# A change to a kernel

A Trainium2 kernel in Tile for eight cores. Each change is traced through the code before it is run; then its result is given, and at the end why.

## The inputs

From the reference program:

~~~python
kernel_name = 'mk_adaln_d1_jaxref_r8_9aa6c8'
~~~

The reference program's inputs, by name, type and shape, before any split over the cores:

~~~text
L0_attn_u: bfloat16 [4, 512, 256]
L0_attn_W_in: bfloat16 [4640, 256]
L0_attn_conv_w: bfloat16 [4352, 1, 4]
L0_attn_conv_b: bfloat16 [4352]
L0_attn_z_bias: bfloat16 [256]
L0_attn_D: bfloat16 [32]
L0_attn_W_out: bfloat16 [256, 256]
L0_ffn_W1: bfloat16 [1024, 256]
L0_ffn_W2: bfloat16 [256, 1024]
L0_ffn_W3: bfloat16 [1024, 256]
L0_c: bfloat16 [4, 256]
L0_wmod: bfloat16 [256, 1536]
~~~

## The kernel

This version passes the check below.

~~~python
import numpy as np
import ml_dtypes
from concourse import mybir
import concourse.bass as bass
from concourse.libnrt import (
    TRN2_NUM_CORES_PER_NODE,
    PhysicalAddress,
    get_dma_mask_from_physical,
    logical_to_physical_core_id,
)
AF = mybir.ActivationFunctionType
ALU = mybir.AluOpType
BF = mybir.dt.bfloat16
F32 = mybir.dt.float32
NODE = TRN2_NUM_CORES_PER_NODE
GROUP = [list(range(8))]
EPS = 1e-5
C_IDENT, C_DM, C_TM, C_END1 = 0, 128, 160, 224
C_U, C_TRI, C_O, C_ONE, C_BLK, C_END2 = 0, 128, 256, 384, 512, 528
def _constants():
    p = np.arange(128)
    k, m = p[:, None], p[None, :]
    same = (k // 64) == (m // 64)
    a = np.zeros((128, C_END1), np.float32)
    a[:, C_IDENT:C_DM] = k == m
    a[:, C_DM:C_TM] = (k % 32) == np.arange(32)[None, :]
    a[:, C_TM:C_END1] = (k % 64) <= np.arange(64)[None, :]
    b = np.zeros((128, C_END2), np.float32)
    b[:, C_U:C_TRI] = same & (k > m)
    b[:, C_TRI:C_O] = same & (k <= m)
    b[:, C_O:C_ONE] = same
    b[:, C_ONE:C_BLK] = 1.0
    b[:, C_BLK:C_END2] = (k // 64) == (np.arange(16)[None, :] // 8)
    h = np.array([[1.0]])
    while h.shape[0] < 128:
        h = np.block([[h, h], [h, -h]])
    h8 = h[:8, :8]
    h8k = np.einsum("ij,dc->dijc", h8, np.eye(32)).reshape(32, 2048)
    return [t.astype(ml_dtypes.bfloat16) for t in (a, b, h, h8k)]
def _ranks(node_id_4):
    phys = [logical_to_physical_core_id(lg, node_id_4, trn_type="TRN2") for lg in range(NODE)]
    return {phys[lg]: (lg, phys) for lg in range(NODE)}
def _spread(mask, start, n):
    es = [e for e in range(16) if mask >> e & 1]
    return sum(1 << es[(start + i) % len(es)] for i in range(n))
def input_shard_spec():
    batch = ("core_a", "core_b")
    every = ("core_a", "core_b", "hbm")
    return {
        "L0_attn_u": (batch, None, None),
        "L0_c": (batch, None),
        "L0_attn_z_bias": ("hbm",),
        "L0_attn_D": ("hbm",),
        "L0_ffn_W1": (every, None),
        "L0_ffn_W3": (every, None),
        "L0_ffn_W2": (every, None),
    }
def kernel(tc, ins, outs):
    ET = mybir.EngineType
    with (
        tc.sbuf_pool(name="sb", bufs=1) as sb,
        tc.psum_pool(name="pa", bufs=2) as pa,
        tc.psum_pool(name="pb", bufs=4) as pb,
        tc.psum_pool(name="pc", bufs=2) as pc,
    ):
        with tc.manual_schedule(engines={ET.PE, ET.Activation, ET.DVE, ET.Pool}):
            _body(tc, ins, outs, sb, pa, pb, pc)
def _body(tc, ins, outs, sb, pa, pb, pc):
    nc = tc.nc
    V, S, G, PE = nc.vector, nc.scalar, nc.gpsimd, nc.tensor
    u = ins["L0_attn_u"]
    W = ins["L0_attn_W_in"]
    k1d, k2d, khd, k8d = [nc.inline_tensor(t, name=f"kc{i}") for i, t in enumerate(_constants())]
    def T(shape, dt, name):
        return sb.tile(shape, dt, name=name)
    def PA():
        return pa.tile([128, 512], F32, name="pa_t", tag="pa_t")
    def PB():
        return pb.tile([128, 512], F32, name="pb_t", tag="pb_t")
    def PC():
        return pc.tile([128, 512], F32, name="pc_t", tag="pc_t")
    def PCb():
        return pc.tile([128, 1024], BF, name="pc_t", tag="pc_t")
    def PBb():
        return pb.tile([128, 1024], BF, name="pb_t", tag="pb_t")
    def PAb():
        return pa.tile([128, 1024], BF, name="pa_t", tag="pa_t")
    K1 = T([128, C_END1], BF, "K1")
    K2 = T([128, C_END2], BF, "K2")
    HAD = T([128, 128], BF, "HAD")
    K8 = T([32, 8, 256], BF, "K8")
    x_t = T([128, 4, 256], BF, "x_t")
    crow = T([2, 128], BF, "crow")
    wm = T([128, 2, 1536], BF, "wm")
    WB = T([128, 8, 256], BF, "WB")
    WC = T([128, 8, 256], BF, "WC")
    Wx = T([128, 256], BF, "Wx")
    Wz = T([128, 256], BF, "Wz")
    WA = T([16, 256], BF, "WA")
    cw = T([17, 512], BF, "cw")
    cb = T([17, 128], BF, "cb")
    zb = T([1, 128], BF, "zb")
    Db = T([128, 16], BF, "Db")
    W1 = T([128, 256], BF, "W1")
    W3 = T([128, 256], BF, "W3")
    W2 = T([32, 1024], BF, "W2")
    WO = T([128, 2, 256], BF, "WO")
    xo = T([128, 2, 256], BF, "xo")
    wmv = ins["L0_wmod"][:, :].rearrange("(k p) n -> p k n", p=128)
    cwd = ins["L0_attn_conv_w"]
    cbd = ins["L0_attn_conv_b"]
    D = nc.sync.dma_start
    E = nc.gpsimd.dma_start
    S.dma_start(out=K1[:], in_=k1d[:, :])
    D(out=x_t[:], in_=u[0].rearrange("(t p) d -> p t d", p=128))
    S.dma_start(out=crow[:], in_=ins["L0_c"][:, :].rearrange("o (k p) -> (o k) p", p=128))
    S.dma_start(out=wm[:, :, 0:512], in_=wmv[:, :, 0:512])
    S.preload_act_table_set("natural_log_exp_and_others")
    hs = nc.sync.partition_id() % 2
    hg = nc.gpsimd.partition_id() % 2
    def wrows(off, n):
        return W[bass.ds(hs * n + off, n), :]
    wbv = W[bass.ds(hs * 1024 + 256, 1024), :].rearrange("(n p) d -> p n d", p=128)
    wcv = W[bass.ds(hs * 1024 + 2304, 1024), :].rearrange("(n p) d -> p n d", p=128)
    D(out=WB[:, 0:4], in_=wbv[:, 0:4])
    D(out=WA[:], in_=wrows(4608, 16))
    D(out=Wx[:], in_=wrows(0, 128))
    D(out=WB[:, 4:8], in_=wbv[:, 4:8])
    def load_cw(src, g, q, h):
        rows = cwd[bass.ds(h * 1024 + 256 + 2048 * src + 512 * g, 512), :, :]
        q(
            out=cw[src * 8 + g * 4:src * 8 + g * 4 + 4, :].rearrange("j (i q) -> j i q", i=4),
            in_=rows.rearrange("(i j r) o k -> j i (r o k)", i=4, j=4),
        )
    E(out=cb[16:17, :], in_=cbd[bass.ds(hg * 128, 128)].rearrange("(a q) -> a q", a=1))
    for src in range(2):
        E(
            out=cb[src * 8:src * 8 + 8, :],
            in_=cbd[bass.ds(hg * 1024 + 256 + 2048 * src, 1024)].rearrange("(t q) -> t q", q=128),
        )
    E(out=cw[16:17, :], in_=cwd[bass.ds(hg * 128, 128), :, :].rearrange("(a r) o k -> a (r o k)", a=1))
    load_cw(0, 0, D, hs)
    load_cw(0, 1, D, hs)
    load_cw(1, 0, D, hs)
    load_cw(1, 1, D, hs)
    D(out=K2[:], in_=k2d[:, :])
    D(out=WC[:], in_=wcv)
    D(out=W1[:], in_=ins["L0_ffn_W1"][:, :])
    D(out=W3[:], in_=ins["L0_ffn_W3"][:, :])
    D(out=W2[:], in_=ins["L0_ffn_W2"][:, :])
    D(out=K8[:].rearrange("p a b -> p (a b)"), in_=k8d[:, :])
    D(out=HAD[:], in_=khd[:, :])
    D(out=Wz[:], in_=wrows(4352, 128))
    E(out=zb[:], in_=ins["L0_attn_z_bias"][:].rearrange("(a q) -> a q", a=1))
    E(out=Db[:], in_=ins["L0_attn_D"][:].partition_broadcast(128))
    D(out=wm[:, :, 512:1536], in_=wmv[:, :, 512:1536])
    D(out=WO[:], in_=ins["L0_attn_W_out"][:, :].rearrange("(k p) c -> p k c", p=128))
    D(
        out=xo[:],
        in_=u[0].rearrange("(q h p) d -> h p q d", q=2, h=2)[bass.ds(hs, 1)].rearrange("h p q d -> p (h q) d"),
    )
    ident = K1[:, C_IDENT:C_DM]
    DM = K1[:, C_DM:C_TM]
    TM = K1[:, C_TM:C_END1]
    Um = K2[:, C_U:C_TRI]
    TRIm = K2[:, C_TRI:C_O]
    OBD = K2[:, C_O:C_ONE]
    ONE = K2[:, C_ONE:C_BLK]
    BLK = K2[:, C_BLK:C_END2]
    P = T([128, 17, 520], BF, "P")
    XC = T([128, 17, 512], BF, "XC")
    og = T([128, 8, 2, 256], BF, "og")
    wrm = T([128, 512], BF, "wrm")
    nhalf = T([128, 4], F32, "nhalf")
    epsb = T([128, 1], F32, "epsb")
    V.memset(wrm[:], 0.0)
    V.memset(epsb[:], EPS)
    G.memset(nhalf[:], -0.5)
    G.memset(P[:, :, 0:3], 0.0)
    V.memset(og[:].rearrange("p r q d -> p (r q d)").bitcast(F32), 0.0)
    def warm(n, alloc):
        w = alloc()
        for _ in range(n):
            PE.matmul(w[:], lhsT=wrm[:, 0:128], rhs=wrm[:], start=True, stop=True)
    warm(9, PC)
    sc = T([128, 2], BF, "sc")
    scb = T([128, 2, 128], BF, "scb")
    modv = T([128, 8], F32, "modv")
    def modvec(half):
        mvp = PC()
        for vi in range(2):
            for dc in range(2):
                col = vi * 2 + dc
                v0 = half * 768 + vi * 256 + dc * 128
                for k in range(2):
                    PE.matmul(
                        mvp[:, col:col + 1], lhsT=wm[:, k, v0:v0 + 128], rhs=sc[:, k:k + 1],
                        start=(k == 0), stop=(k == 1),
                    )
        c0 = half * 4
        V.tensor_copy(modv[:, c0:c0 + 2], mvp[:, 0:2])
        V.tensor_scalar(modv[:, c0 + 2:c0 + 4], in0=mvp[:, 2:4], scalar1=1.0, scalar2=None, op0=ALU.add)
    WTx = T([128, 2, 128], BF, "WTx")
    WTz = T([128, 2, 128], BF, "WTz")
    WTA = T([128, 2, 16], BF, "WTA")
    WTB = T([128, 2, 1024], BF, "WTB")
    WTC = T([128, 2, 1024], BF, "WTC")
    def small_T(dst, src, n, eng="v", alloc=None):
        tp = (alloc or PCb)()
        for k in range(2):
            PE.transpose(tp[:, k * n:k * n + n], src[:n, k * 128:k * 128 + 128], ident[:n, :n])
        o = dst[:].rearrange("p k n -> p (k n)")
        if eng == "v":
            V.tensor_copy(o, tp[:, :2 * n])
        else:
            S.copy(o, tp[:, :2 * n])
    def big_T(dst, src, g, eng, alloc=None):
        for k in range(2):
            tp = (alloc or PCb)()
            for i in range(4):
                PE.transpose(tp[:, i * 128:i * 128 + 128], src[:, g * 4 + i, k * 128:k * 128 + 128], ident)
            o = dst[:, k, g * 512:g * 512 + 512].rearrange("p (j i r) -> p i j r", i=4, j=4)
            s_ = tp[:, 0:512].rearrange("p (i j r) -> p i j r", i=4, j=4)
            if eng[k] == "v":
                V.tensor_copy(o, s_)
            else:
                S.copy(o, s_)
    e1 = T([2, 128], F32, "e1")
    sc2 = T([2, 128], BF, "sc2")
    st1 = T([128, 4, 6], F32, "st1")
    mv1 = T([128, 4, 2], F32, "mv1")
    rs1 = T([128, 4], F32, "rs1")
    xh = T([128, 4, 256], BF, "xh")
    hT = T([128, 2, 512], BF, "hT")
    S.activation(e1[:], crow[:], AF.Exp, scale=-1.0)
    V.bn_stats(st1[:, 0, :], x_t[:, 0, :])
    V.bn_stats(st1[:, 1, :], x_t[:, 1, :])
    V.tensor_scalar(e1[:], in0=e1[:], scalar1=1.0, scalar2=1e18, op0=ALU.add, op1=ALU.min)
    S.activation(e1[:], e1[:], AF.Ln)
    S.activation(e1[:], e1[:], AF.Exp, scale=-1.0)
    V.bn_stats(st1[:, 2, :], x_t[:, 2, :])
    V.bn_stats(st1[:, 3, :], x_t[:, 3, :])
    for t in range(4):
        V.bn_aggr(mv1[:, t, :], st1[:, t, :])
    S.activation(rs1[:], mv1[:, :, 1], AF.Ln, bias=epsb[:])
    S.activation(rs1[:], rs1[:], AF.Exp, scale=-0.5)
    V.tensor_tensor(sc2[:], in0=e1[:], in1=crow[:], op=ALU.mult)
    def xhat(t, eng):
        eng.tensor_scalar(
            xh[:, t, :], in0=x_t[:, t, :], scalar1=mv1[:, t, 0:1], scalar2=rs1[:, t:t + 1],
            op0=ALU.subtract, op1=ALU.mult,
        )
    tp = PCb()
    PE.transpose(tp[:, 0:2], sc2[:], ident[:2, :2])
    xhat(3, G)
    xhat(0, V)
    V.tensor_copy(sc[:], tp[:, 0:2])
    G.tensor_copy(scb[:], sc[:].unsqueeze(2).to_broadcast([128, 2, 128]))
    xhat(1, V)
    xhat(2, V)
    modvec(0)
    big_T(WTB, WB, 0, "sv")
    small_T(WTA, WA, 16)
    small_T(WTx, Wx, 128, "s")
    warm(2, PA)
    htp = [PCb(), PAb()]
    for t in (0, 1, 2, 3):
        for dc in range(2):
            PE.transpose(htp[dc][:, t * 128:t * 128 + 128], xh[:, t, dc * 128:dc * 128 + 128], ident)
    V.tensor_scalar(
        hT[:, 0, :], in0=htp[0][:, 0:512], scalar1=modv[:, 2:3], scalar2=modv[:, 0:1], op0=ALU.mult, op1=ALU.add
    )
    S.activation(hT[:, 1, :], htp[1][:, 0:512], AF.Identity, scale=modv[:, 3:4], bias=modv[:, 1:2])
    cwT = T([128, 4, 18], BF, "cwT")
    cbT = T([128, 17], F32, "cbT")
    dg = T([128, 4, 16, 32], BF, "dg")
    dgx = T([128, 4, 128], BF, "dgx")
    cwp = PCb()
    for k in range(4):
        PE.transpose(cwp[:, k * 18:k * 18 + 17], cw[:].rearrange("g (q k) -> g k q", k=4)[:, k], ident[:17, :17])
    PE.transpose(cwp[:, 80:97], cb[:], ident[:17, :17])
    V.tensor_copy(cwT[:, :, 0:17], cwp[:, 0:72].rearrange("p (k g) -> p k g", k=4)[:, :, 0:17])
    V.tensor_copy(cbT[:], cwp[:, 80:97])
    def diag(gg, eng):
        eng.tensor_tensor(
            dg[:, :, gg * 4:gg * 4 + 4, :],
            in0=DM.unsqueeze(1).unsqueeze(1).to_broadcast([128, 4, 4, 32]),
            in1=cwT[:, :, gg * 4:gg * 4 + 4].unsqueeze(3).to_broadcast([128, 4, 4, 32]), op=ALU.mult,
        )
    diag(0, V)
    share = T([128, 768], BF, "share")
    fw = T([128, 8, 768], BF, "fw")
    hin = T([128, 256], BF, "hin")
    def ffn_weights():
        tp = PBb()
        for wi, w_ in enumerate((W1, W3)):
            for k in range(2):
                PE.transpose(tp[:, (wi * 2 + k) * 128:(wi * 2 + k) * 128 + 128], w_[:, k * 128:k * 128 + 128], ident)
        S.copy(share[:, 0:512], tp[:, 0:512])
        hp = PB()
        for i in range(8):
            PE.matmul(hp[:, 0:256], lhsT=W2[:, i * 128:i * 128 + 128], rhs=K8[:, i, :], start=(i == 0), stop=(i == 7))
        S.copy(hin[:], hp[:, 0:256])
    def ffn_weights2():
        hp = PC()
        PE.matmul(hp[:, 0:256], lhsT=HAD[:], rhs=hin[:], start=True, stop=True)
        S.activation(share[:, 512:768], hp[:, 0:256], AF.Copy, scale=1.0 / 32.0)
    def ffn_share():
        with tc.collective(replica_groups=GROUP, shared_outs=[fw[:]], sems=1) as cc:
            cc.remote_dma_broadcast_einops(fw[:], share[:], remote_sem=cc.sems[0], repeat="R p f -> S p R f")
            cc.wait_inc(cc.sems[0], 16, acquire=[fw[:]])
    DVE_P = ()
    ring = [0]
    def PR():
        ring[0] += 1
        return PA() if ring[0] % 2 else PC()
    def project(slot, lhs):
        ps = PR()
        for k in range(2):
            PE.matmul(ps[:], lhsT=lhs(k), rhs=hT[:, k, :], start=(k == 0), stop=(k == 1))
        if slot in DVE_P:
            V.tensor_copy(P[:, slot, 3:515], ps[:])
        else:
            S.copy(P[:, slot, 3:515], ps[:])
    def project_group(gg, js=range(4)):
        WT, g = (WTB, gg) if gg < 2 else (WTC, gg - 2)
        for j in js:
            c0 = g * 512 + j * 128
            project(gg * 4 + j, lambda k: WT[:, k, c0:c0 + 128])
    def bias_evac(s_, src, eng):
        if eng == "v":
            V.tensor_scalar(XC[:, s_, :], in0=src[:], scalar1=cbT[:, s_:s_ + 1], scalar2=None, op0=ALU.add)
        else:
            S.activation(XC[:, s_, :], src[:], AF.Identity, bias=cbT[:, s_:s_ + 1])
    def conv_group(gg, eng):
        cv = [PB() for _ in range(4)]
        for k in range(4):
            for i in range(4):
                for j in range(4):
                    PE.matmul(
                        cv[i][32 * j:32 * j + 32, :],
                        lhsT=dg[32 * i:32 * i + 32, k, gg * 4 + j, :],
                        rhs=P[32 * i:32 * i + 32, gg * 4 + j, k:k + 512],
                        start=(k == 0), stop=(k == 3),
                    )
        for i in range(4):
            bias_evac(gg * 4 + i, cv[i], eng[i])
    adt = T([128, 4, 16], BF, "adt")
    ap_ = PC()
    for t in range(4):
        for k in range(2):
            PE.matmul(
                ap_[:, t * 16:t * 16 + 16], lhsT=hT[:, k, t * 128:t * 128 + 128], rhs=WTA[:, k, :],
                start=(k == 0), stop=(k == 1),
            )
    t1 = T([128, 64], F32, "t1")
    t2 = T([128, 64], F32, "t2")
    S.activation(t1[:], ap_[:, 0:64], AF.Abs)
    V.tensor_scalar(t2[:], in0=ap_[:, 0:64], scalar1=0.0, scalar2=None, op0=ALU.max)
    S.activation(t1[:], t1[:], AF.Exp, scale=-1.0)
    S.activation(t1[:], t1[:], AF.Ln, bias=1.0)
    V.scalar_tensor_tensor(
        adt[:].rearrange("p t h -> p (t h)"), in0=t1[:], scalar=-1.0, in1=t2[:], op0=ALU.mult, op1=ALU.subtract
    )
    R = T([128, 4, 16, 64], BF, "R")
    def rtile(t, eng):
        eng.tensor_tensor(
            R[:, t], in0=TM.unsqueeze(1).to_broadcast([128, 16, 64]),
            in1=adt[:, t, :].unsqueeze(2).to_broadcast([128, 16, 64]), op=ALU.mult,
        )
    for t in range(4):
        rtile(t, G)
    project_group(0)
    diag(1, V)
    big_T(WTB, WB, 1, "vv")
    diag(2, V)
    V.tensor_tensor(
        dgx[:], in0=ident.unsqueeze(1).to_broadcast([128, 4, 128]),
        in1=cwT[:, :, 16:17].to_broadcast([128, 4, 128]), op=ALU.mult,
    )
    conv_group(0, "vvvv")
    project_group(1)
    project(16, lambda k: WTx[:, k, :])
    L = T([128, 8, 512], BF, "L")
    def lidx(g, e, cpp):
        return g * 4 + cpp * 2 + e
    def decay(cpp, g, e):
        sg = PR()
        PE.matmul(
            sg[:], lhsT=Um,
            rhs=R[:, 2 * cpp:2 * cpp + 2, 8 * g:8 * g + 8, :].rearrange("p c (t e) l -> p e c t l", e=2)[:, e],
            start=True, stop=True,
        )
        li = lidx(g, e, cpp)
        S.activation(L[:, li, :], sg[:], AF.Exp)
        G.tensor_tensor(
            L[:, li, :].rearrange("p (s l) -> p s l", l=64),
            in0=L[:, li, :].rearrange("p (s l) -> p s l", l=64),
            in1=TM.unsqueeze(1).to_broadcast([128, 8, 64]), op=ALU.mult,
        )
    dp = PC()
    for i, m_ in enumerate((Um, TRIm)):
        PE.matmul(dp[:, i * 64:i * 64 + 64], lhsT=m_, rhs=adt[:].rearrange("p t h -> p (t h)"), start=True, stop=True)
    av = adt[:].rearrange("p t (i e) -> p e t i", e=2)
    for e in range(2):
        for par in range(2):
            PE.matmul(
                dp[64 * e:64 * e + 64, 128 + 32 * par:160 + 32 * par],
                lhsT=OBD[:, 64 * par:64 * par + 64], rhs=av[:, e], start=True, stop=True,
            )
    dec = T([128, 2, 4, 16], F32, "dec")
    decH = T([128, 2, 4, 8], F32, "decH")
    S.activation(dec[:].rearrange("p a t h -> p (a t h)"), dp[:, 0:128], AF.Exp)
    S.activation(decH[:].rearrange("p r t i -> p (r t i)"), dp[:, 128:192], AF.Exp)
    gs = T([128, 512], F32, "gs")
    gm = T([128, 512], F32, "gm")
    gab = T([128, 2, 256], BF, "gab")
    W2g = T([128, 8, 8, 32], BF, "W2g")
    WoT = T([128, 2, 256], BF, "WoT")
    def gates():
        gp = PB()
        for vi, v0 in enumerate((512, 1280)):
            for k in range(2):
                PE.matmul(
                    gp[:, vi * 256:vi * 256 + 256], lhsT=scb[:, k, :], rhs=wm[:, k, v0:v0 + 256],
                    start=(k == 0), stop=(k == 1),
                )
        V.tensor_scalar(gs[:], in0=gp[:], scalar1=0.0, scalar2=2.0, op0=ALU.is_ge, op1=ALU.mult)
        S.activation(gm[:], gp[:], AF.Abs)
        V.tensor_scalar(gm[:], in0=gm[:], scalar1=0.25, scalar2=None, op0=ALU.max)
        V.scalar_tensor_tensor(
            gab[:].rearrange("p a d -> p (a d)"), in0=gs[:], scalar=1.0, in1=gm[:], op0=ALU.subtract, op1=ALU.mult
        )
    def wo_t():
        tp = PBb()
        for s_ in range(2):
            for k in range(2):
                PE.transpose(tp[:, s_ * 256 + k * 128:s_ * 256 + k * 128 + 128], WO[:, k, s_ * 128:s_ * 128 + 128], ident)
        V.tensor_tensor(
            WoT[:], in0=tp[:, 0:512].rearrange("p (s d) -> p s d", s=2),
            in1=gab[:, 0:1].to_broadcast([128, 2, 256]), op=ALU.mult,
        )
    def w2gate():
        for i in range(0, 8, 2):
            V.tensor_tensor(
                W2g[:, i:i + 2],
                in0=fw[:, :, 512 + i * 32:512 + i * 32 + 64].rearrange("p r (i d) -> p i r d", i=2),
                in1=gab[:, 1].rearrange("p (r d) -> p r d", r=8).unsqueeze(1).to_broadcast([128, 2, 8, 32]),
                op=ALU.mult,
            )
    xtok = T([128, 4, 16, 8], BF, "xtok")
    xd = T([128, 4, 16, 8], BF, "xd")
    xD = T([128, 4, 16, 8], BF, "xD")
    def conv_x():
        cx = PB()
        for k in range(4):
            PE.matmul(cx[:], lhsT=dgx[:, k, :], rhs=P[:, 16, k:k + 512], start=(k == 0), stop=(k == 3))
        bias_evac(16, cx, "v")
    def x_tok():
        tp = PBb()
        for t in range(4):
            PE.transpose(tp[:, t * 128:t * 128 + 128], XC[:, 16, t * 128:t * 128 + 128], ident)
        V.tensor_copy(xtok[:].rearrange("p t h q -> p (t h q)"), tp[:, 0:512])
        V.tensor_tensor(
            xd[:].rearrange("p t h q -> p (t h) q"), in0=xtok[:].rearrange("p t h q -> p (t h) q"),
            in1=dec[:, 0].rearrange("p t h -> p (t h)").unsqueeze(2).to_broadcast([128, 64, 8]), op=ALU.mult,
        )
    def x_skip():
        G.tensor_tensor(
            xD[:], in0=xtok[:],
            in1=Db[:].unsqueeze(1).unsqueeze(3).to_broadcast([128, 4, 16, 8]), op=ALU.mult,
        )
    decay(0, 0, 0)
    decay(0, 0, 1)
    conv_x()
    gates()
    big_T(WTC, WC, 0, "ss", PBb)
    wo_t()
    x_tok()
    diag(3, V)
    small_T(WTz, Wz, 128, "v", PBb)
    modvec(1)
    decay(1, 0, 0)
    decay(1, 0, 1)
    ffn_weights()
    big_T(WTC, WC, 1, "vs", PBb)
    conv_group(1, "vsvs")
    ffn_weights2()
    decay(0, 1, 0)
    decay(0, 1, 1)
    project_group(2, (0, 1))
    ffn_share()
    x_skip()
    Bt = T([128, 4, 1024], BF, "Bt")
    def btok(t, eng):
        tp = PBb()
        for i in range(8):
            PE.transpose(tp[:, i * 128:i * 128 + 128], XC[:, i, t * 128:t * 128 + 128], ident)
        if eng == "v":
            V.tensor_copy(Bt[:, t, :], tp[:])
        else:
            S.copy(Bt[:, t, :], tp[:])
    btok(0, "v")
    btok(1, "v")
    project_group(2, (2, 3))
    btok(2, "v")
    decay(1, 1, 0)
    decay(1, 1, 1)
    btok(3, "v")
    stb = [PC(), PC()]
    for t in range(4):
        for i in range(8):
            for par in range(2):
                PE.matmul(
                    stb[par][:, t * 128 + i * 16:t * 128 + i * 16 + 16],
                    lhsT=Bt[64 * par:64 * par + 64, t, i * 128:i * 128 + 128],
                    rhs=xd[64 * par:64 * par + 64, t, 2 * i:2 * i + 2, :],
                    start=True, stop=True,
                )
    Sm = T([128, 4, 2, 8, 16], F32, "Sm")
    for par in range(2):
        V.tensor_tensor(
            Sm[:, :, par], in0=stb[par][:].rearrange("p (t i q) -> p t i q", t=4, i=8),
            in1=BLK.unsqueeze(1).unsqueeze(1).to_broadcast([128, 4, 8, 16]), op=ALU.mult,
        )
    Hb = T([128, 8, 128], BF, "Hb")
    Hf = [T([128, 128], F32, f"Hf{c}") for c in range(3)]
    smv = Sm[:].rearrange("p t r i q -> p (t r) (i q)")
    def hstep(c):
        if c == 0:
            G.tensor_copy(Hb[:, 1, :], smv[:, 0])
            return
        prev = smv[:, 0] if c == 1 else Hf[(c - 1) % 3][:]
        cur = Hf[c % 3][:]
        G.tensor_tensor(
            cur.rearrange("p (i q) -> p i q", q=16), in0=prev.rearrange("p (i q) -> p i q", q=16),
            in1=decH[:, c % 2, c // 2, :].unsqueeze(2).to_broadcast([128, 8, 16]), op=ALU.mult,
        )
        G.tensor_tensor(cur, in0=cur, in1=smv[:, c], op=ALU.add)
        G.tensor_copy(Hb[:, c + 1, :], cur)
    MT = T([128, 8, 512], BF, "MT")
    ST = T([128, 2, 512], BF, "ST")
    def scores(cpp, g, alloc, stage=()):
        sp = [alloc(), alloc()]
        for c in range(2):
            for t in range(4):
                i = g * 4 + t
                for par in range(2):
                    tok = (2 * cpp + c) * 128 + par * 64
                    for e in range(2):
                        s0 = (c * 4 + t) * 64
                        PE.matmul(
                            sp[e][64 * par:64 * par + 64, s0:s0 + 64],
                            lhsT=XC[64 * e:64 * e + 64, i, tok:tok + 64],
                            rhs=XC[64 * e:64 * e + 64, 8 + i, tok:tok + 64],
                            start=True, stop=True,
                        )
        for e in range(2):
            li = lidx(g, e, cpp)
            if e in stage:
                S.copy(ST[:, cpp, :], sp[e][:])
                V.tensor_tensor(MT[:, li, :], in0=ST[:, cpp, :], in1=L[:, li, :], op=ALU.mult)
            else:
                V.tensor_tensor(MT[:, li, :], in0=sp[e][:], in1=L[:, li, :], op=ALU.mult)
    y1 = T([128, 4, 16, 8], BF, "y1")
    xy = T([128, 4, 16, 8], BF, "xy")
    def inter(q):
        yi = PA()
        if q == 0:
            V.memset(yi[0:64, 0:128], 0.0)
        for c in range(max(1, 4 * q), 4 * q + 4):
            par, t = c % 2, c // 2 - 2 * q
            for i in range(8):
                PE.matmul(
                    yi[64 * par:64 * par + 64, t * 128 + i * 16:t * 128 + i * 16 + 16],
                    lhsT=XC[:, 8 + i, c * 64:c * 64 + 64], rhs=Hb[:, c, i * 16:i * 16 + 16],
                    start=True, stop=True,
                )
        ts = slice(2 * q, 2 * q + 2)
        V.tensor_tensor(
            y1[:, ts].rearrange("p t h q -> p (t h) q"), in0=yi[:, 0:256].rearrange("p (a q) -> p a q", q=8),
            in1=dec[:, 1, ts].rearrange("p t h -> p (t h)").unsqueeze(2).to_broadcast([128, 32, 8]), op=ALU.mult,
        )
        V.tensor_tensor(xy[:, ts], in0=y1[:, ts], in1=xD[:, ts], op=ALU.add)
    y3 = T([128, 4, 128], BF, "y3")
    yT = T([128, 512], BF, "yT")
    def outy(q, alloc):
        yy = [alloc(), alloc()]
        for par in range(2):
            q0 = 64 * par
            PE.matmul(
                yy[par][q0:q0 + 64, 0:256], lhsT=ident[q0:q0 + 64, q0:q0 + 64],
                rhs=xy[q0:q0 + 64, 2 * q:2 * q + 2].rearrange("p t h q -> p (t h q)"),
                start=True, stop=False, skip_group_check=True,
            )
        for t in range(2):
            for h in range(16):
                for par in range(2):
                    q0 = 64 * par
                    li = lidx(h // 8, h % 2, q)
                    s0 = (t * 4 + (h % 8) // 2) * 64
                    PE.matmul(
                        yy[par][q0:q0 + 64, t * 128 + h * 8:t * 128 + h * 8 + 8],
                        lhsT=MT[q0:q0 + 64, li, s0:s0 + 64], rhs=xtok[q0:q0 + 64, 2 * q + t, h, :],
                        start=False, stop=(t == 1 and h == 15), skip_group_check=True,
                    )
        for par in range(2):
            q0 = 64 * par
            V.tensor_tensor(
                y3[q0:q0 + 64, 2 * q:2 * q + 2].rearrange("p t q -> p (t q)"), in0=yy[par][q0:q0 + 64, 0:256],
                in1=gate[q0:q0 + 64, 2 * q:2 * q + 2].rearrange("p t q -> p (t q)"), op=ALU.mult,
            )
    def ytrans(q):
        tp = PAb()
        for t in range(2):
            PE.transpose(tp[:, t * 128:t * 128 + 128], y3[:, 2 * q + t, :], ident)
        S.copy(yT[:, 256 * q:256 * q + 256], tp[:, 0:256])
    yr = [T([128, 2, 128], BF, f"yr{q}") for q in range(2)]
    def exchange(q):
        with tc.collective(replica_groups=GROUP, shared_outs=[yr[q][:]], sems=1, alternate_barrier_sems=True) as cc:
            for arm in tc.SwitchCoreId([mybir.EngineType.Pool], n=4 * NODE):
                lg, phys = _ranks(arm.node_id_4 & 1)[arm.pa.phys]
                me = lg % 2
                for dst_lg in (lg ^ 1, lg):
                    pa_ = PhysicalAddress.from_phys(phys[dst_lg])
                    t0 = 256 * q + (dst_lg % 2) * 128
                    cc.remote_dma(
                        yr[q][:, me, :], yT[:, t0:t0 + 128], remote_sem=cc.sems[0],
                        pid=pa_.pnc, routing_id=pa_.rid,
                        dma_engine_mask=_spread(get_dma_mask_from_physical(arm.pa.phys, phys[dst_lg]), 8 * (dst_lg % 2), 8),
                    )
            cc.wait_inc(cc.sems[0], 16, acquire=[yr[q][:]])
    x2 = T([128, 2, 256], F32, "x2")
    xh2 = T([128, 2, 256], BF, "xh2")
    h2 = T([128, 2, 2, 128], BF, "h2")
    hid = T([128, 2, 8, 128], BF, "hid")
    sgt = T([128, 2, 2, 512], BF, "sgt")
    x3 = T([128, 2, 256], BF, "x3")
    def oproj(q):
        op_ = PA()
        for s_ in range(2):
            PE.matmul(op_[:, 0:256], lhsT=yr[q][:, s_, :], rhs=WoT[:, s_, :], start=(s_ == 0), stop=(s_ == 1))
        V.tensor_tensor(x2[:, q, :], in0=op_[:, 0:256], in1=xo[:, q, :], op=ALU.add)
        st = T([128, 6], F32, f"l2st{q}")
        mv = T([128, 2], F32, f"l2mv{q}")
        rs = T([128, 1], F32, f"l2rs{q}")
        V.bn_stats(st[:], x2[:, q, :])
        V.bn_aggr(mv[:], st[:])
        V.tensor_scalar(rs[:], in0=mv[:, 1:2], scalar1=EPS, scalar2=None, op0=ALU.add)
        G.tensor_tensor(rs[:], in0=rs[:], in1=nhalf[:, 0:1], op=ALU.pow)
        V.tensor_scalar(
            xh2[:, q, :], in0=x2[:, q, :], scalar1=mv[:, 0:1], scalar2=rs[:], op0=ALU.subtract, op1=ALU.mult
        )
    def h2t(q):
        tp = PCb()
        for dc in range(2):
            PE.transpose(tp[:, dc * 128:dc * 128 + 128], xh2[:, q, dc * 128:dc * 128 + 128], ident)
        for dc in range(2):
            V.tensor_scalar(
                h2[:, q, dc, :], in0=tp[:, dc * 128:dc * 128 + 128], scalar1=modv[:, 6 + dc:7 + dc],
                scalar2=modv[:, 4 + dc:5 + dc], op0=ALU.mult, op1=ALU.add,
            )
    def ffn1(q):
        for r in range(2):
            pg, pl = PB(), PB()
            for w_, dst in ((0, pg), (1, pl)):
                for i in range(4):
                    for k in range(2):
                        c0 = (w_ * 2 + k) * 128
                        PE.matmul(
                            dst[:, i * 128:i * 128 + 128], lhsT=fw[:, r * 4 + i, c0:c0 + 128], rhs=h2[:, q, k, :],
                            start=(k == 0), stop=(k == 1),
                        )
            S.activation(sgt[:, q, r, :], pg[:], AF.Silu)
            V.tensor_tensor(
                hid[:, q, 4 * r:4 * r + 4, :].rearrange("p a n -> p (a n)"), in0=sgt[:, q, r, :], in1=pl[:], op=ALU.mult
            )
    def ffn2(q):
        fo = PC()
        for i in range(8):
            PE.matmul(
                fo[:, 0:256], lhsT=hid[:, q, i, :], rhs=W2g[:, i].rearrange("p r d -> p (r d)"),
                start=(i == 0), stop=(i == 7),
            )
        V.tensor_tensor(x3[:, q, :], in0=fo[:, 0:256], in1=x2[:, q, :], op=ALU.add)
    ov = outs[0][:, :, :].rearrange("b (q h p) d -> q h p b d", q=2, h=2)
    def gather(q):
        with tc.collective(replica_groups=GROUP, shared_outs=[og[:, :, q, :]], sems=1, alternate_barrier_sems=True) as cc:
            for arm in tc.SwitchCoreId([mybir.EngineType.Pool], n=4 * NODE):
                lg, phys = _ranks(arm.node_id_4 & 1)[arm.pa.phys]
                r = lg % 8
                dst = phys[lg - r]
                pa_ = PhysicalAddress.from_phys(dst)
                cc.remote_dma(
                    og[:, (r % 2) * 4 + r // 2, q, :], x3[:, q, :], remote_sem=cc.sems[0],
                    pid=pa_.pnc, routing_id=pa_.rid,
                    dma_engine_mask=_spread(get_dma_mask_from_physical(arm.pa.phys, dst), 2 * r, 2),
                )
                if r == 0:
                    cc.wait_inc(cc.sems[0], 16, acquire=[og[:, :, q, :]])
        for h in range(2):
            D(out=ov[q, h], in_=og[:, 4 * h:4 * h + 4, q, :])
    for c in range(7):
        hstep(c)
    zp = PA()
    PE.matmul(zp[:], lhsT=ONE[0:1, :], rhs=zb[:].unsqueeze(1).to_broadcast([1, 4, 128]), start=True, stop=False, skip_group_check=True)
    for t in range(4):
        for k in range(2):
            PE.matmul(
                zp[:, t * 128:t * 128 + 128], lhsT=hT[:, k, t * 128:t * 128 + 128], rhs=WTz[:, k, :],
                start=False, stop=(t == 3 and k == 1), skip_group_check=True,
            )
    gate = T([128, 4, 128], BF, "gate")
    S.preload_act_table_set("silu_and_others")
    S.activation(gate[:].rearrange("p t q -> p (t q)"), zp[:], AF.Silu)
    conv_group(2, "vsvs")
    w2gate()
    project_group(3, (0, 1, 2))
    scores(0, 0, PB, (1,))
    project_group(3, (3,))
    scores(1, 0, PB, (1,))
    conv_group(3, "svsv")
    scores(0, 1, PC, (1,))
    inter(0)
    scores(1, 1, PB, (1,))
    outy(0, PC)
    inter(1)
    ytrans(0)
    exchange(0)
    outy(1, PC)
    oproj(0)
    ytrans(1)
    exchange(1)
    h2t(0)
    ffn1(0)
    oproj(1)
    ffn2(0)
    h2t(1)
    gather(0)
    ffn1(1)
    ffn2(1)
    gather(1)
~~~

## The check

Each version is built for the chip and then run in the instruction-level simulator with its race detector on. The run must end, and the outputs must be finite and agree with the reference within bounds. A version can fail by a data race, a semaphore race, a deadlock, NaN or inf, wrong values, a read of memory that it has not written, or a refusal by the build. The simulator fills memory that was never written with NaN and refuses most reads of bytes that still belong to an earlier tile. Tile gives a tile its slot at its first write; tiles of one tag take their slots in the order in which the code first writes them, while other ready work may be reordered; a deadlock over slots is found when the kernel is built.

## Change 1, to the kernel above

~~~diff
--- before.py
+++ after.py
@@ -178,8 +178,8 @@
     G.memset(nhalf[:], -0.5)
     G.memset(P[:, :, 0:3], 0.0)
     V.memset(og[:].rearrange("p r q d -> p (r q d)").bitcast(F32), 0.0)
-    def warm(n, alloc):
-        w = alloc()
+    def warm(n, alloc, tile_=None):
+        w = tile_ or alloc()
         for _ in range(n):
             PE.matmul(w[:], lhsT=wrm[:, 0:128], rhs=wrm[:], start=True, stop=True)
     warm(9, PC)
@@ -484,7 +484,7 @@
     decay(1, 0, 1)
     ffn_weights()
     big_T(WTC, WC, 1, "vs", PBb)
-    conv_group(1, "vsvs")
+    conv_group(1, "vvvs")
     ffn_weights2()
     decay(0, 1, 0)
     decay(0, 1, 1)
@@ -565,9 +565,9 @@
     y1 = T([128, 4, 16, 8], BF, "y1")
     xy = T([128, 4, 16, 8], BF, "xy")
     def inter(q):
-        yi = PA()
+        yi = PB()
         if q == 0:
-            V.memset(yi[0:64, 0:128], 0.0)
+            PE.matmul(yi[0:64, 0:128], lhsT=wrm[:, 0:64], rhs=wrm[:, 0:128], start=True, stop=True)
         for c in range(max(1, 4 * q), 4 * q + 4):
             par, t = c % 2, c // 2 - 2 * q
             for i in range(8):
@@ -584,30 +584,35 @@
         V.tensor_tensor(xy[:, ts], in0=y1[:, ts], in1=xD[:, ts], op=ALU.add)
     y3 = T([128, 4, 128], BF, "y3")
     yT = T([128, 512], BF, "yT")
-    def outy(q, alloc):
-        yy = [alloc(), alloc()]
+    ybank = [None, None]
+    def outy_mm(q, par, t, h, start):
+        q0 = 64 * par
+        li = lidx(h // 8, h % 2, q)
+        s0 = (t * 4 + (h % 8) // 2) * 64
+        PE.matmul(
+            ybank[q][par][q0:q0 + 64, t * 128 + h * 8:t * 128 + h * 8 + 8],
+            lhsT=MT[q0:q0 + 64, li, s0:s0 + 64], rhs=xtok[q0:q0 + 64, 2 * q + t, h, :],
+            start=start, stop=False, skip_group_check=True,
+        )
+    def outy_a(q, alloc):
+        ybank[q] = [alloc(), alloc()]
+        for t in range(2):
+            for h in range(8):
+                for par in range(2):
+                    outy_mm(q, par, t, h, t == 0 and h == 0)
+    def outy_b(q):
         for par in range(2):
             q0 = 64 * par
+            for t in range(2):
+                for h in range(8, 16):
+                    outy_mm(q, par, t, h, False)
             PE.matmul(
-                yy[par][q0:q0 + 64, 0:256], lhsT=ident[q0:q0 + 64, q0:q0 + 64],
+                ybank[q][par][q0:q0 + 64, 0:256], lhsT=ident[q0:q0 + 64, q0:q0 + 64],
                 rhs=xy[q0:q0 + 64, 2 * q:2 * q + 2].rearrange("p t h q -> p (t h q)"),
-                start=True, stop=False, skip_group_check=True,
-            )
-        for t in range(2):
-            for h in range(16):
-                for par in range(2):
-                    q0 = 64 * par
-                    li = lidx(h // 8, h % 2, q)
-                    s0 = (t * 4 + (h % 8) // 2) * 64
-                    PE.matmul(
-                        yy[par][q0:q0 + 64, t * 128 + h * 8:t * 128 + h * 8 + 8],
-                        lhsT=MT[q0:q0 + 64, li, s0:s0 + 64], rhs=xtok[q0:q0 + 64, 2 * q + t, h, :],
-                        start=False, stop=(t == 1 and h == 15), skip_group_check=True,
-                    )
-        for par in range(2):
-            q0 = 64 * par
+                start=False, stop=True, skip_group_check=True,
+            )
             V.tensor_tensor(
-                y3[q0:q0 + 64, 2 * q:2 * q + 2].rearrange("p t q -> p (t q)"), in0=yy[par][q0:q0 + 64, 0:256],
+                y3[q0:q0 + 64, 2 * q:2 * q + 2].rearrange("p t q -> p (t q)"), in0=ybank[q][par][q0:q0 + 64, 0:256],
                 in1=gate[q0:q0 + 64, 2 * q:2 * q + 2].rearrange("p t q -> p (t q)"), op=ALU.mult,
             )
     def ytrans(q):
@@ -636,8 +641,9 @@
     hid = T([128, 2, 8, 128], BF, "hid")
     sgt = T([128, 2, 2, 512], BF, "sgt")
     x3 = T([128, 2, 256], BF, "x3")
-    def oproj(q):
+    def oproj(q, n):
         op_ = PA()
+        warm(n, None, op_)
         for s_ in range(2):
             PE.matmul(op_[:, 0:256], lhsT=yr[q][:, s_, :], rhs=WoT[:, s_, :], start=(s_ == 0), stop=(s_ == 1))
         V.tensor_tensor(x2[:, q, :], in0=op_[:, 0:256], in1=xo[:, q, :], op=ALU.add)
@@ -651,8 +657,9 @@
         V.tensor_scalar(
             xh2[:, q, :], in0=x2[:, q, :], scalar1=mv[:, 0:1], scalar2=rs[:], op0=ALU.subtract, op1=ALU.mult
         )
-    def h2t(q):
+    def h2t(q, n):
         tp = PCb()
+        warm(n, PC)
         for dc in range(2):
             PE.transpose(tp[:, dc * 128:dc * 128 + 128], xh2[:, q, dc * 128:dc * 128 + 128], ident)
         for dc in range(2):
@@ -660,9 +667,10 @@
                 h2[:, q, dc, :], in0=tp[:, dc * 128:dc * 128 + 128], scalar1=modv[:, 6 + dc:7 + dc],
                 scalar2=modv[:, 4 + dc:5 + dc], op0=ALU.mult, op1=ALU.add,
             )
-    def ffn1(q):
-        for r in range(2):
+    def ffn1(q, rs, n=0):
+        for r in rs:
             pg, pl = PB(), PB()
+            warm(n, None, pg)
             for w_, dst in ((0, pg), (1, pl)):
                 for i in range(4):
                     for k in range(2):
@@ -720,23 +728,26 @@
     project_group(3, (3,))
     scores(1, 0, PB, (1,))
     conv_group(3, "svsv")
-    scores(0, 1, PC, (1,))
+    outy_a(0, PC)
+    outy_a(1, PA)
+    scores(0, 1, PB, (1,))
     inter(0)
+    inter(1)
     scores(1, 1, PB, (1,))
-    outy(0, PC)
-    inter(1)
+    outy_b(0)
     ytrans(0)
     exchange(0)
-    outy(1, PC)
-    oproj(0)
+    outy_b(1)
     ytrans(1)
+    oproj(0, 2)
     exchange(1)
-    h2t(0)
-    ffn1(0)
-    oproj(1)
+    h2t(0, 2)
+    ffn1(0, (0,))
+    oproj(1, 0)
+    ffn1(0, (1,))
+    h2t(1, 0)
+    ffn1(1, (0, 1))
     ffn2(0)
-    h2t(1)
     gather(0)
-    ffn1(1)
     ffn2(1)
     gather(1)
~~~

### Trace

**Step 1. The hunks, in order.**
- `warm` takes `tile_`, and `w = tile_ or alloc()`. It may now write a caller's PSUM tile.
- `conv_group(1, "vvvs")`: the `bias_evac` of i=1 moves from ScalarE to VectorE. Its write to `XC[:, 5]` is otherwise unchanged.
- `inter`: `yi` moves from tag pa_t to pb_t. The VectorE memset of `yi[0:64, 0:128]` becomes a matmul of `wrm` zeros.
- `outy` is split into `outy_a` (heads 0–7, opens the banks) and `outy_b` (heads 8–15, identity matmul, `y3` evacuation). `ybank[q]` keeps two tiles alive between them.
- `oproj(q, n)`: `n` warm matmuls into `op_`.
- `h2t(q, n)`: `warm(n, PC)` between `tp = PCb()` and the transposes.
- `ffn1(q, rs, n=0)`: a loop over `rs`, with an optional warm into `pg`.
- Tail: a new order, with `outy_a(0, PC)`, `outy_a(1, PA)` and both `inter` calls before `outy_b(0)`. `ytrans`, `exchange` and `gather` bodies are unchanged.

**Step 2. `warm` and the conv engine.** `wrm` is [128, 512] BF and memset at the top. `lhsT=wrm[:, 0:128], rhs=wrm[:]` fills one bank. Whether `tile_ or alloc()` treats a tile object as true is not printed. Where `n` is 0 the loop makes no write, so a tile it names takes no slot.

For conv, VectorE runs `tensor_scalar` from PSUM with `scalar1=cbT[:, 5:6]`, fp32 and written long before. One PSUM tensor input is legal, and the output is SBUF.

**Step 3. `inter`'s zero matmul.** For q=0, `lhsT=wrm[:, 0:64]` and `rhs=wrm[:, 0:128]` give 64 partitions × 128 columns of zeros. Then c=1 writes partitions 64–127, t=0; c=2 writes 0–63, columns 128–255; c=3 writes 64–127, columns 128–255. Does a later `start=True` harm the zeros? The PSUM page of the Trainium skill says such a matmul clears bits, not data, and nothing accumulates here. All of `yi[:, 0:256]` is written. For q=1, c runs 4..7 and covers both halves; `Hb[:, 7]` comes from `hstep(6)`. The values hold.

**Step 4. `outy` sums.** In `outy_a(0, PC)`, the first trip is t=0, h=0, with start=True for each `par` in its own bank and half. A middle trip, t=0, h=7, is at columns 56–63 with start=False. The last, t=1, h=7, is at columns 184–191. Each column is clear after the first start, so its first write overwrites. `outy_b` fills h=8..15 (columns 64–127 and 192–255). Then the identity matmul with start=False adds `xy` onto 256 columns that all have their bits set. The group is right, provided no other start lands in that bank and half; each tile is a whole bank, so none does.

The operands also exist: `outy_a` needs li = `lidx(0, e, q)`, that is `MT` from `scores(0,0)` and `scores(1,0)`, both earlier. `outy_b` needs g=1, from `scores(0,1)` and `scores(1,1)`, also earlier. `xy` comes from both `inter` calls.

**Step 5. PB and PC across the new tail.** PB has four slots. `conv_group(3)` uses 4, `scores(0,1)` 2, `inter(0)` 1, `inter(1)` 1, and `scores(1,1)` 2. The last two wait for the `scores(0,1)` tiles, whose readers (`S.copy(ST...)`, `V.tensor_tensor(MT...)`) come earlier in code. Each earlier tile has its last reader before a later tile needs the slot, so PB has no cycle.

PC: `ybank[0]` takes both slots at `outy_a(0)`. They are last read by the two `V.tensor_tensor` of `outy_b(0)`. The next PC writer is `h2t(0, 2)`, after that. Between them no PC or PCb tile is written, since `scores(0,1)` moved to PB. In `h2t` the warm tile is written before `tp`, and two slots hold both. PC closes.

**Step 6. PA.** The pool is `tc.psum_pool(name="pa", bufs=2)`, one tag pa_t shared by `PA()` and `PAb()`. The walk goes from `project_group(3)`:
- Earlier PA tiles (`zp` and the ring's `project` tiles) are drained by `S.activation(gate...)` and `S.copy(P...)`, all earlier in code.
- `outy_a(1, PA)`: `ybank[1] = [alloc(), alloc()]`. At t=0, h=0, par=0 writes the first tile and par=1 the second. Both PA slots are now taken: 2 of 2.
- Last accesses of those tiles: the matmuls and the `V.tensor_tensor(y3...)` inside `outy_b(1)`.
- `scores(0,1,PB)`, `inter(0)`, `inter(1)`, `scores(1,1,PB)`: all PB. `outy_b(0)`: no new tile.
- `ytrans(0)`: `tp = PAb()`, then `PE.transpose(tp[:, 0:128], y3[:, 0, :], ident)`. This is a third pa_t tile while two are live.
- `exchange(0)`, then `outy_b(1)`.

Can a slot come free before that transpose? Both holders are released only after `outy_b(1)`, which the code places after `ytrans(0)`. On TensorE, `outy_b(1)`'s matmuls follow the transpose.

**Step 7. Could `outy_b(1)` go ahead of the blocked transpose?** Its operands are ready and it needs no new slot, so a free scheduler might hoist it. But the body runs under `with tc.manual_schedule(engines={ET.PE, ET.Activation, ET.DVE, ET.Pool})`, which names PE and DVE, and the tail is arranged by hand in PE order. Taken at its name, PE keeps code order: the transpose waits for a PA slot, the slot waits for `outy_b(1)`'s matmuls and evacuation, and those wait behind the transpose on PE. That is a cycle. The implementation of `manual_schedule` is not printed, which leaves the only doubt.

The former code had no such hold: `outy(1, PC)` opened and closed its banks in one call, and `inter` released its PA tile at once. The diff moved `inter` off PA but left `ytrans` on `PAb()`.

**Step 8. Remaining places.** In `oproj(0, 2)`, two warms write `op_` [128, 512]; then s_=0 with start=True overwrites columns 0–255, which alone are read. `ffn1(0, (0,))` and `ffn1(0, (1,))` write the separate halves `hid[:, 0, 0:4]` and `[4:8]` before `ffn2(0)`. `h2t(1, 0)` precedes `ffn1(1, ...)`, and `x2`, `xh2` and `h2` are indexed by q. `gather(0)` still follows `ffn2(0)`, and `exchange` order 0 then 1 is unchanged. No new fault appears here.

**Step 9. Weighing.** The arithmetic and PSUM flags stay right. The fault met first is the third pa_t tile in `ytrans(0)` with both slots held until `outy_b(1)`. With PE in code order it is certain on every schedule, and the build's slot allocation should find it. The forecast is a deadlock over PSUM slots.

Verdict before the run: it deadlocks (chance of passing: 6 in 100).

### Result

The version deadlocked.

~~~text
concourse.bass_interp.DeadlockException: Deadlock detected!
Tile pa_t_1301 (needed by I-1302, InstMatmult from kernel.py::621) is waiting for a slot of tag 'pa_t' (without tag= or offset=, a tile's tag is its name) of pool 'pa' (bufs=2); all of that tag's slots are held by pa_t_1094, pa_t_1095.
If the tiles on a line above must be live at the same time, raise bufs= for their tag or give some of them another tag.
Core 0, ins I-1303, InstMatmult from kernel.py::621 deadlocked waiting for instruction I-1302, InstMatmult from kernel.py::621 to start in instruction I-1303
Core 0, ins I-1304, InstTensorCopy from kernel.py::622 deadlocked waiting for instruction I-1303, InstMatmult from kernel.py::621 to complete in instruction I-1304
Core 0, ins I-1304, InstTensorCopy from kernel.py::622 deadlocked waiting for instruction I-1302, InstMatmult from kernel.py::621 to complete in instruction I-1304
Core 0, ins I-1309, BassTileSwitchBlock from kernel.py::626 deadlocked waiting for instruction I-1304, InstTensorCopy from kernel.py::622 to complete in instruction I-1309
Core 0, ins I-2334, InstRemoteWaitInc from kernel.py::637 deadlocked waiting for instruction I-2231, InstRemoteDMAHostgenTriggerAnt from kernel.py::632 to start in instruction I-2334
Core 0, ins I-2334, InstRemoteWaitInc from kernel.py::637 deadlocked waiting for instruction I-1929, InstRemoteDMAHostgenTriggerAnt from kernel.py::632 to start in instruction I-2334
Core 0, ins I-2334, InstRem
~~~

## Trying a fix

Steps 6 and 7 found this: pa_t_1301, which I-1302 at line 621 must write, is the `PAb()` tile of `ytrans(0)`; pa_t_1094 and pa_t_1095 are `ybank[1]`. `ytrans` can take a tag that `outy_b(0)` has just freed, namely pc_t, so the new order stays.

~~~diff
--- before.py
+++ after.py
@@ -617,5 +617,5 @@
             )
     def ytrans(q):
-        tp = PAb()
+        tp = PCb()
         for t in range(2):
             PE.transpose(tp[:, t * 128:t * 128 + 128], y3[:, 2 * q + t, :], ident)
~~~

By `ytrans(0)` both pc_t tiles of `ybank[0]` have had their last reads in `outy_b(0)`, so its transpose gets a slot. `outy_b(1)` then frees pa_t before `oproj(0, 2)`. In pc_t, `ytrans(1)` and the two tiles of `h2t(0, 2)` follow readers that come earlier in code. The banks have one size. The remaining risk is a second fault in the reordered tail that the build's deadlock hid; the walk over PB, the written-bits and the collectives shows none. Chance of passing: 90 in 100.

The patched version passed the check.

The patched version passed in the simulator; it was not run on a chip. The run confirms that `ytrans` finds a pc_t slot and that no second fault stood behind the deadlock. The patch cures the fault and keeps the whole new order. It gives up one thing: `ytrans` now shares pc_t with `h2t`. Issuing `outy_b(1)` before `ytrans(0)` would also free the slots, but would put it ahead of `ytrans(0)` and `exchange(0)`, which the code before the change also issued before its second `outy`.

## Why change 1 failed

The deciding rule is that a tile takes its slot at its first write and keeps it until its last access. The first half is stated with the check. Before the change, `outy(1, PC)` stood after `ytrans(0)` and held PC slots, and `inter` released its PA tile within its own call, so `PAb()` in `ytrans` always met a slot that earlier code had let go.

On a chip. The build stops while the instructions are being ordered, so no program exists and nothing reaches a chip.

The trace in hindsight. The forecast was right, and by the real cause. Step 6 decided it by counting the slots, and Step 7 closed the cycle.

Two points rested on unprinted code. Step 7 took `manual_schedule` at its name, and the result settles that `outy_b(1)` was not moved ahead. Step 2 left open whether a tile object is true in `tile_ or alloc()`. The patched version settles it, since `oproj` passes `None` as `alloc`, which could not be called. Step 8 named no further fault, and the patched version's pass bears that out.

To carry over. When a change splits a function so that its PSUM tiles stay live across later calls, walk that tag's slots from first write to last access in the engine's code order, counting every helper that allocates from the same tag.
